# A change to a kernel

A Trainium2 kernel in raw Bass. Each change is traced through the code before it is run; then its result is given, and at the end why.

## The inputs

From the reference program:

~~~python
kernel_name = 'mk_cond_resid_d2_seqx_r8_f7ff6c'
~~~

The reference program's inputs, by name, type and shape:

~~~text
x: float32 [128, 32, 512]
itok_B_78_3631: int32 [128]
itok_B_2_6: int32 [128]
L0_cond_log_dt: float32 [32]
L0_cond_C: float32 [32, 64, 2]
L0_cond_log_A_real: float32 [32, 64]
L0_cond_A_imag: float32 [32, 64]
L0_cond_D: float32 [32]
L1_cond_W_gate: float32 [1376, 512]
L1_cond_W_up: float32 [1376, 512]
L1_cond_W_down: float32 [512, 1376]
L1_cond_A_gate: float32 [1, 16, 16, 512]
L1_cond_B_gate: float32 [1, 16, 1376, 16]
L1_cond_A_up: float32 [1, 16, 16, 512]
L1_cond_B_up: float32 [1, 16, 1376, 16]
L1_cond_A_down: float32 [1, 16, 16, 1376]
L1_cond_B_down: float32 [1, 16, 512, 16]
~~~

## The kernel

This version passes the check below.

~~~python
from contextlib import ExitStack
import concourse.bass as bass
from concourse import mybir
F32 = mybir.dt.float32
F16 = mybir.dt.float16
I32 = mybir.dt.int32
ALU = mybir.AluOpType
ACT = mybir.ActivationFunctionType
P = 128
NB, NH, NL = 128, 32, 512
NST = 64
FF = 1376
R = 16
NAD = 16
KL = NL // P
FT = (FF + P - 1) // P
FLAST = FF - (FT - 1) * P
FH0 = 6 * P
FH1 = FF - FH0
FHS = [FH0, FH1]
CA, CC = 16, 32
KROW = NL + P
NW = 2 * KL * FF + FT * NL
WD0 = 2 * KL * FF
WCH = WD0 // NH
TB = 8
NT = NB // TB
TOK = TB * NH
Q = TOK // P
assert WD0 % NH == 0 and WCH <= NL
S_X, S_W, S_T, S_ACT, S_T2 = 8.0, 256.0, 4.0, 4.0, 2.0
G_SCALE = S_X * S_W
O_SCALE = S_ACT * S_W
assert S_T * S_W == 0.5 * G_SCALE and S_T2 * S_W == 0.5 * O_SCALE
TWO_PI = 6.283185307179586
PI_HI = 6.28125
PI_LO = TWO_PI - PI_HI
LN2 = 0.6931471805599453
LN2_HI = 0.693145751953125
LN2_LO = LN2 - LN2_HI
MAGIC = 12582912.0
EXP_C = [1 / 5040, 1 / 720, 1 / 120, 1 / 24, 1 / 6, 0.5, 1.0, 1.0]
NLA = 2 * KL * R * NAD // 4
NLB = FF // 2
OFF_B = 4 * NLA
OFF_D = OFF_B + 8 * NLB
DPARTS = [("Ad", g, 4 * FT * R) for g in range(4)] + [("Bd", blk, NL) for blk in range(2)]
def build(nc, xt, wall, lora, par, dvec, length, adapter, out):
    ctx = ExitStack()
    with ctx:
        def sb(name, shape, dt):
            return ctx.enter_context(nc.sbuf_tensor(name, shape, dt))
        def sem(name):
            return ctx.enter_context(nc.semaphore(name))
        krev = nc.dram_tensor("krev", [NH, KROW], F32, kind="Internal").ap()
        a_scr = nc.dram_tensor("a_scr", [NAD, P, 2, 2 * KL * R], F16, kind="Internal").ap()
        b_scr = nc.dram_tensor("b_scr", [NAD, 3, R, 2, FF], F16, kind="Internal").ap()
        ad_scr = nc.dram_tensor("ad_scr", [NAD, P, 2, FT * R], F16, kind="Internal").ap()
        bd_scr = nc.dram_tensor("bd_scr", [NAD, 2, R, 2, NL], F16, kind="Internal").ap()
        w_hi = sb("w_hi", [P, NW], F16)
        w_lo = sb("w_lo", [P, NW], F16)
        x1 = sb("x1", [P, KL, NH, NB], F32)
        up_lora = sb("up_lora", [P, 4 * 2 * FF], F16)
        b_half = [up_lora[:, 0:8 * FH0].rearrange("p (j g f) -> p j g f", j=4, g=2),
                  up_lora[:, 8 * FH0:8 * FF].rearrange("p (j g f) -> p j g f", j=4, g=2)]
        a_buf = sb("a_buf", [P, TB, 2, KL, 2 * R], F16)
        ad_buf = sb("ad_buf", [P, TB, 2, FT, R], F16)
        down_lora = sb("down_lora", [P, 2 * FT * R * TB], F16)
        bd_buf = down_lora[:, 0:Q * 2 * NL].rearrange("p (q e n) -> p q e n", q=Q, e=2)
        xstage = sb("xstage", [P, 2, 2, KL, TB, NH], F16)
        wring = sb("wring", [P, 4, NL], F32)
        act_hl = sb("act_hl", [P, FT, 2, TOK], F16)
        s_ring = act_hl[:, :, :, :].rearrange("p m e t -> p (m e t)")[:, 0:4 * 2 * NL].bitcast(F32)\
            .rearrange("p (s n) -> p s n", s=4)
        toep = xstage[:, 1].rearrange("p e k b h -> p (e k b h)").bitcast(F32).rearrange("p (s n) -> p s n", s=2)
        t_mov = sb("t_mov", [P, 2, 2, Q, P], F16)
        sg = sb("sg", [P, 2, TOK], F32)
        af = sb("af", [P, 2, TOK], F32)
        out_sb = sb("out_sb", [P, Q, NL], F32)
        mask = sg[:].rearrange("p a n -> p (a n)").rearrange("p (k b) -> p k b", k=KL)
        ym = out_sb
        sel = sb("sel", [P, Q * 2, R], F32)
        val = sb("val", [P, Q * 2, 3, R], F16)
        tt = sb("tt", [P, Q * 2, 2, 3 * R], F16)
        t2 = sb("t2", [P, Q, P], F16)
        t2a = sb("t2a", [P, Q, P], F16)
        ident = sb("ident", [P, P], F16)
        ident_x = sb("ident_x", [P, P], F16)
        pair_sel = sb("pair_sel", [P, 2], F32)
        half_pi = sb("half_pi", [P, 1], F32)
        adapter_sb = sb("adapter_sb", [1, NB], I32)
        wf = [w_hi[:, :].bitcast(F32), w_lo[:, :].bitcast(F32)]
        NE = CA + CC + 1
        NX = NH * NE
        def tmp(i, n0, shape):
            n = 1
            for s in shape:
                n *= s
            v = wf[i][:, n0:n0 + n]
            if len(shape) == 2:
                v = v.rearrange("p (a b) -> p a b", a=shape[0])
            return v
        theta = tmp(0, 0, [NH, NE])
        turns = tmp(0, NX, [NH, NE])
        sin_t = tmp(0, 2 * NX, [NH, NE])
        cos_t = tmp(0, 3 * NX, [NH, NE])
        mag_t = tmp(0, 4 * NX, [NH, NE])
        FAC1, STEP, FAC2 = slice(0, CA), CA, slice(CA + 1, NE)
        abs_t = tmp(1, 0, [NH, NE])
        fac2 = tmp(1, NX, [NH, CC])
        g1 = tmp(1, 2 * NX, [NH, CA])
        g2 = tmp(1, 2 * NX + NH * CA, [NH, CA])
        ksb = tmp(1, 2 * NX + 2 * NH * CA + NH * CC, [NH, CC])
        at1 = 2 * NX + 2 * NH * CA + 2 * NH * CC
        lags = wf[1][:, at1:at1 + NE]
        ioti = wf[1][:, at1 + 64:at1 + 64 + KL * NB]
        leni = wf[1][:, at1 + 64 + KL * NB:at1 + 64 + KL * NB + NB].bitcast(I32)
        lenf = wf[1][:, at1 + 64 + KL * NB + NB:at1 + 64 + KL * NB + 2 * NB]
        at1 += 64 + KL * NB + 2 * NB
        zrow = wf[1][0:NH, at1:at1 + P]
        onehot = wf[1][0:1, at1 + P:at1 + P + CA]
        dval = wf[1][0:1, at1 + P + CA:at1 + P + CA + NH]
        small0 = at1 + P + CA + NH
        s0 = [0]
        def col(n=NH):
            s0[0] += n
            assert small0 + s0[0] <= NW // 2
            return wf[1][:, small0 + s0[0] - n:small0 + s0[0]]
        params = col(5 * NH)
        ex_in = params[:, 0:2 * NH]
        a_im, c_re, c_im = [params[:, i * NH:(i + 1) * NH] for i in (2, 3, 4)]
        ex_k, ex_r, ex_p, ex_o = [col(2 * NH) for _ in range(4)]
        a_re, d_re, d_im, e_re, e_im, w_re, w_im, den, ct_re, ct_im, u1, u2, coef_p, coef_q = \
            [col() for _ in range(14)]
        ps = ctx.enter_context(nc.psum_tensor("ps", [P, 8, 512], F32))
        s_par = sem("s_par")
        s_x = sem("s_x")
        s_pool = sem("s_pool")
        s_v = sem("s_v")
        s_a = sem("s_a")
        s_k = sem("s_k")
        s_kd = sem("s_kd")
        assert FT % 2 == 1
        HB = 4
        HT = 8
        B_AT = (2,4)
        SPLIT_AT = {2: (0, 1), 3: (2,), 4: (3, 4), 5: (5,), 6: (6,), 7: (7, 8), 8: (9,), 9: (10,)}
        PIECE_AT = {0: 0, 1: 1, 2: 2, 3: 3, 5: 4, 6: 5}
        assert NH // HT * 2 == 8
        s_s = [sem(f"s_s{i}") for i in range(HB)]
        s_r = sem("s_r")
        s_w = [sem(f"s_w{i}") for i in range(HB)]
        s_y = sem("s_y")
        s_ym = sem("s_ym")
        s_x1 = sem("s_x1")
        s_wh = sem("s_wh")
        s_wl = sem("s_wl")
        s_ai = [sem(f"s_ai{i}") for i in range(4)]
        s_ah0 = sem("s_ah0")
        s_al0 = sem("s_al0")
        s_as = sem("s_as")
        s_bi = [sem(f"s_bi{i}") for i in range(2)]
        s_bh = sem("s_bh")
        s_bl = sem("s_bl")
        s_bs = [sem(f"s_bs{i}") for i in range(2)]
        s_di = [sem(f"s_di{i}") for i in range(2)]
        s_dh = sem("s_dh")
        s_dl = sem("s_dl")
        s_ds = [sem(f"s_ds{i}") for i in range(2)]
        s_mag = sem("s_mag")
        s_ga = sem("s_ga")
        s_gb = [sem(f"s_gb{i}") for i in range(2)]
        s_gad = sem("s_gad")
        s_gbd = sem("s_gbd")
        s_xh = sem("s_xh")
        s_xl = sem("s_xl")
        s_ta = sem("s_ta")
        s_tt = sem("s_tt")
        s_tp = sem("s_tp")
        s_tm = sem("s_tm")
        s_sel = sem("s_sel")
        s_val = sem("s_val")
        s_t2h = sem("s_t2h")
        s_gu = sem("s_gu")
        s_sg = sem("s_sg")
        s_af = sem("s_af")
        s_ah = sem("s_ah")
        s_al = sem("s_al")
        s_d = sem("s_d")
        s_t2 = sem("s_t2")
        s_t2p = sem("s_t2p")
        s_t2a = sem("s_t2a")
        s_acc = sem("s_acc")
        s_ev0 = sem("s_ev0")
        s_ev1 = sem("s_ev1")
        s_out = sem("s_out")
        def wait(eng, s, v):
            if not isinstance(v, int) or v > 0:
                eng.wait_ge(s, v)
        block = ctx.enter_context(nc.Block())
        NPAR = 4
        def parts(flat, n):
            return flat[:, 0:2 * n].bitcast(F32), flat[:, 2 * n:3 * n], flat[:, 3 * n:4 * n]
        def piece_a(i):
            return parts(up_lora[:, 2 * FF * i:2 * FF * (i + 1)], NLA)
        def piece_b(blk):
            return parts(up_lora[:, 2 * FF * blk:2 * FF * (blk + 1)], NLB)
        def piece_d(i):
            flat = down_lora[:, :] if i % 2 else ad_buf[:].rearrange("p b e k r -> p (b e k r)")
            return parts(flat, DPARTS[i][2])
        OFF = [OFF_D + sum(n for _, _, n in DPARTS[:i]) for i in range(len(DPARTS))]
        STORES = [sum({"Ad": 2, "Bd": 4}[DPARTS[k][0]] for k in range(i % 2, i + 1, 2)) for i in range(len(DPARTS))]
        V_STEP = {}
        V_KSB = [0]
        def vector_part_a(dve, v):
            n = [0]
            def step(ins, name=None):
                n[0] += 1
                ins.then_inc(s_v, 1)
                dve.wait_ge(s_v, n[0])
                if name:
                    V_STEP[name] = n[0]
            def exp_poly(x, k, r, p, o):
                step(v.tensor_scalar(k, x, 1 / LN2, -125.0, ALU.mult, ALU.max))
                step(v.tensor_scalar(k, k, 126.0, MAGIC, ALU.min, ALU.add))
                step(v.tensor_scalar(k, k, MAGIC, None, ALU.subtract))
                step(v.scalar_tensor_tensor(r, k, -LN2_HI, x, ALU.mult, ALU.add))
                step(v.scalar_tensor_tensor(r, k, -LN2_LO, r, ALU.mult, ALU.add))
                step(v.tensor_scalar(p, r, EXP_C[0], None, ALU.mult))
                for c in EXP_C[1:-1]:
                    step(v.scalar_tensor_tensor(p, p, c, r, ALU.add, ALU.mult))
                step(v.tensor_scalar(o.bitcast(I32), k, 127.0, 8388608.0, ALU.add, ALU.mult))
                step(v.scalar_tensor_tensor(o, p, 1.0, o, ALU.add, ALU.mult))
            def bc(x, m):
                return x.unsqueeze(2).to_broadcast([x.shape[0], NH, m])
            dve.wait_ge(s_par, 16 * NPAR)
            exp_poly(ex_in, ex_k, ex_r, ex_p, ex_o)
            dt = ex_o[:, 0:NH]
            step(v.tensor_scalar(a_re, ex_o[:, NH:2 * NH], -1.0, None, ALU.mult))
            step(v.tensor_tensor(d_re, a_re, dt, ALU.mult), "d_re")
            step(v.tensor_tensor(d_im, a_im, dt, ALU.mult))
            dve.wait_ge(s_pool, 13)
            lagb = lags.unsqueeze(1).to_broadcast([P, NH, NE])
            step(v.tensor_tensor(theta, bc(d_im, NE), lagb, ALU.mult))
            step(v.tensor_scalar(turns, theta, 1 / TWO_PI, MAGIC, ALU.mult, ALU.add))
            step(v.tensor_scalar(turns, turns, MAGIC, None, ALU.subtract))
            step(v.scalar_tensor_tensor(theta, turns, -PI_HI, theta, ALU.mult, ALU.add))
            step(v.scalar_tensor_tensor(theta, turns, -PI_LO, theta, ALU.mult, ALU.add))
            step(v.tensor_scalar(theta, theta, 3.1415925, -3.1415925, ALU.min, ALU.max), "theta")
            step(v.scalar_tensor_tensor(abs_t, theta, -1.0, theta, ALU.mult, ALU.max), "abs_theta")
            step(v.tensor_tensor(u1, a_re, a_re, ALU.mult))
            step(v.tensor_tensor(u2, a_im, a_im, ALU.mult))
            step(v.tensor_tensor(u1, u1, u2, ALU.add))
            step(v.reciprocal(den, u1))
            exp_poly(d_re, ex_k[:, 0:NH], ex_r[:, 0:NH], ex_p[:, 0:NH], ex_o[:, 0:NH])
            dve.wait_ge(s_a, 4)
            step(v.tensor_tensor(e_re, ex_o[:, 0:NH], cos_t[:, :, STEP], ALU.mult))
            step(v.tensor_tensor(e_im, ex_o[:, 0:NH], sin_t[:, :, STEP], ALU.mult))
            step(v.tensor_scalar(e_re, e_re, 1.0, None, ALU.subtract))
            step(v.tensor_tensor(u1, e_re, a_re, ALU.mult))
            step(v.tensor_tensor(u2, e_im, a_im, ALU.mult))
            step(v.tensor_tensor(u1, u1, u2, ALU.add))
            step(v.tensor_tensor(w_re, u1, den, ALU.mult))
            step(v.tensor_tensor(u1, e_im, a_re, ALU.mult))
            step(v.tensor_tensor(u2, e_re, a_im, ALU.mult))
            step(v.tensor_tensor(u1, u1, u2, ALU.subtract))
            step(v.tensor_tensor(w_im, u1, den, ALU.mult))
            step(v.tensor_tensor(u1, c_re, w_re, ALU.mult))
            step(v.tensor_tensor(u2, c_im, w_im, ALU.mult))
            step(v.tensor_tensor(ct_re, u1, u2, ALU.subtract))
            step(v.tensor_tensor(u1, c_re, w_im, ALU.mult))
            step(v.tensor_tensor(u2, c_im, w_re, ALU.mult))
            step(v.tensor_tensor(ct_im, u1, u2, ALU.add))
            top, low = slice(0, NST), slice(NST, 2 * NST)
            step(v.tensor_scalar(coef_p[top], ct_re[top], 2.0, None, ALU.mult))
            step(v.tensor_scalar(coef_p[low], ct_im[low], -2.0, None, ALU.mult))
            step(v.tensor_scalar(coef_q[top], ct_im[top], -2.0, None, ALU.mult))
            step(v.tensor_scalar(coef_q[low], ct_re[low], -2.0, None, ALU.mult))
            step(v.tensor_tensor(g1, bc(coef_p, CA), cos_t[:, :, FAC1], ALU.mult))
            step(v.tensor_tensor(g2, bc(coef_q, CA), sin_t[:, :, FAC1], ALU.mult))
            step(v.tensor_tensor(g1, g1, g2, ALU.add))
            step(v.tensor_tensor(g1, g1, mag_t[:, :, FAC1], ALU.mult))
            dve.wait_ge(s_a, 5)
            step(v.tensor_tensor(fac2, mag_t[:, :, FAC2], sin_t[:, :, FAC2], ALU.mult), "factors")
            step(v.tensor_copy(lenf, leni))
            step(v.tensor_tensor(mask, lenf.unsqueeze(1).to_broadcast([P, KL, NB]),
                                 ioti.rearrange("p (k b) -> p k b", k=KL), ALU.is_gt))
            step(v.memset(pair_sel[:], 0.0))
            for b in range(4):
                step(v.memset(pair_sel[32 * b:32 * b + 32, b % 2:b % 2 + 1], 1.0))
            dve.wait_ge(s_k, 1)
            step(v.tensor_copy(ksb[0:CA, 0:16].rearrange("p h c -> p (h c)"), ps[0:CA, 4, :]))
            V_KSB[0] = n[0]
        @block.vector
        def _(dve):
            v = nc.vector
            vector_part_a(dve, v)
            def head(h, j):
                dve.wait_ge(s_y, h + 1)
                v.tensor_tensor(ym[:, j % 2, :], ps[:, j % 2, :], mask.rearrange("p k b -> p (k b)"),
                                ALU.mult).then_inc(s_ym, 1)
                dve.wait_ge(s_wh, h + 1)
                v.scalar_tensor_tensor(w_lo[:, bass.ds(h * WCH, WCH)], wring[:, j % HB, 0:WCH], S_W,
                                       w_hi[:, bass.ds(h * WCH, WCH)], ALU.mult, ALU.subtract).then_inc(s_wl, 1)
                xs = x1[:, :, bass.ds(h, 1), :].rearrange("p k a b -> p k (a b)")
                dve.wait_ge(s_ym, h + 1)
                v.tensor_tensor(xs, xs, ym[:, j % 2, :].rearrange("p (k b) -> p k b", k=KL),
                                ALU.add).then_inc(s_x1, 1)
            def piece_b_lo(g, blk):
                raw, hi, lo = piece_b(blk)
                dve.wait_ge(s_bh, g * 2 + blk + 1)
                v.scalar_tensor_tensor(lo, raw, S_W, hi, ALU.mult, ALU.subtract).then_inc(s_bl, 1)
            dve.wait_ge(s_x, 16 * (NH // HB))
            with dve.Fori(0, NH // HT) as g:
                for j in range(HT):
                    head(g * HT + j, j)
                    if j in B_AT:
                        piece_b_lo(g, B_AT.index(j))
            dve.wait_ge(s_x1, NH)
            def stage_lo(t, par):
                dve.wait_ge(s_xh, t + 1)
                for k in range(KL):
                    v.scalar_tensor_tensor(xstage[:, par, 1, k].rearrange("p b h -> p h b"),
                                           x1[:, k, :, bass.ds(t * TB, TB)], S_X,
                                           xstage[:, par, 0, k].rearrange("p b h -> p h b"),
                                           ALU.mult, ALU.subtract).then_inc(s_xl, 1)
            def lora_pairs(t):
                dve.wait_ge(s_ta, t + 1)
                for b in range(4):
                    rows = slice(32 * b, 32 * b + 32)
                    v.tensor_scalar(sel[rows].rearrange("p (q g) r -> p q (g r)", q=Q),
                                    ps[rows, 7, 0:Q * P].rearrange("p (q n) -> p q n", q=Q)
                                    [:, :, 2 * R * b:2 * R * b + 2 * R],
                                    S_T / G_SCALE, None, ALU.mult).then_inc(s_sel, 1)
                dve.wait_ge(s_sel, (t + 1) * 4)
                v.tensor_copy(val[:, :, 0, :], sel[:]).then_inc(s_val, 1)
                v.tensor_copy(val[:, :, 2, :], sel[:]).then_inc(s_val, 1)
                dve.wait_ge(s_val, t * 3 + 2)
                v.scalar_tensor_tensor(val[:, :, 1, :], sel[:], 1.0, val[:, :, 0, :], ALU.mult,
                                       ALU.subtract).then_inc(s_val, 1)
                dve.wait_ge(s_val, t * 3 + 3)
                wait(dve, s_tp, t)
                for j in range(2):
                    v.tensor_scalar(tt[:, :, j, :], val[:].rearrange("p n e r -> p n (e r)"),
                                    pair_sel[:, j:j + 1], None, ALU.mult).then_inc(s_tt, 1)
            def lora_down(t):
                dve.wait_ge(s_d, (t + 1) * FT)
                wait(dve, s_t2p, t)
                for b in range(4):
                    rows = slice(32 * b, 32 * b + 32)
                    v.tensor_scalar(t2[rows, :, 2 * R * b:2 * R * b + R], ps[rows, 4:6, R * b:R * b + R],
                                    S_T2 / O_SCALE, None, ALU.mult).then_inc(s_t2h, 1)
                dve.wait_ge(s_t2h, (t + 1) * 4)
                for b in range(4):
                    rows = slice(32 * b, 32 * b + 32)
                    v.scalar_tensor_tensor(t2[rows, :, 2 * R * b + R:2 * R * (b + 1)],
                                           ps[rows, 4:6, R * b:R * b + R], S_T2 / O_SCALE,
                                           t2[rows, :, 2 * R * b:2 * R * b + R],
                                           ALU.mult, ALU.subtract).then_inc(s_t2, 1)
            def down_turned(t):
                dve.wait_ge(s_t2p, t + 1)
                wait(dve, s_acc, t)
                v.tensor_copy(t2a[:], ps[:, 6, 0:P].bitcast(F16).rearrange("p (q n) -> p q n", q=Q))\
                    .then_inc(s_t2a, 1)
            def evacuate(t):
                dve.wait_ge(s_acc, t + 1)
                wait(dve, s_out, t * 16)
                v.tensor_scalar(out_sb[:, 1, :], ps[:, 3, :], 1 / O_SCALE, None, ALU.mult).then_inc(s_ev1, 1)
            def block_act(t, par, m):
                n = t * FT + m
                turn = (par + m) % 2
                rows = slice(0, min(P, FF - m * P))
                dve.wait_ge(s_sg, n + 1)
                v.scalar_tensor_tensor(af[rows, turn], ps[rows, turn, TOK:2 * TOK], S_ACT / G_SCALE,
                                       sg[rows, turn], ALU.mult, ALU.mult).then_inc(s_af, 1)
                dve.wait_ge(s_ah, n + 1)
                v.tensor_tensor(act_hl[rows, m, 1], af[rows, turn], act_hl[rows, m, 0],
                                ALU.subtract).then_inc(s_al, 1)
            def piece_d_lo(i):
                raw, hi, lo = piece_d(i)
                dve.wait_ge(s_dh, i + 1)
                v.scalar_tensor_tensor(lo, raw, S_W, hi, ALU.mult, ALU.subtract).then_inc(s_dl, 1)
            def down_lo(m):
                dve.wait_ge(s_wh, NH + m + 1)
                v.scalar_tensor_tensor(w_lo[:, WD0 + m * NL:WD0 + (m + 1) * NL], wring[:, m % HB, :], S_W,
                                       w_hi[:, WD0 + m * NL:WD0 + (m + 1) * NL], ALU.mult,
                                       ALU.subtract).then_inc(s_wl, 1)
            def tile(t, par, first, last):
                for m in range(FT):
                    block_act(t, par, m)
                    if first and m in PIECE_AT:
                        piece_d_lo(PIECE_AT[m])
                    for d in SPLIT_AT.get(m, ()) if first else ():
                        down_lo(d)
                    if m == 0 and not first:
                        lora_down(t - 1)
                    if m == 1 and not first:
                        down_turned(t - 1)
                    if m == 2 and not first:
                        evacuate(t - 1)
                    if m == 3 and not last:
                        stage_lo(t + 1, 1 - par)
                    if m == 6 and not last:
                        lora_pairs(t + 1)
            stage_lo(0, 0)
            lora_pairs(0)
            tile(0, 0, True, False)
            with dve.Fori(0, (NT - 2) // 2) as g:
                tile(g * 2 + 1, 1, False, False)
                tile(g * 2 + 2, 0, False, False)
            tile(NT - 1, 1, False, True)
            lora_down(NT - 1)
            down_turned(NT - 1)
            evacuate(NT - 1)
        @block.scalar
        def _(act):
            s = nc.scalar
            def piece_a_hi(i):
                raw, hi, _ = piece_a(i)
                act.wait_ge(s_ai[i], 16)
                s.activation(hi, raw, ACT.Copy, scale=S_W).then_inc(s_ah0, 1)
                act.wait_ge(s_ah0, 2 * i + 1)
                s.activation(raw, raw, ACT.Copy, scale=S_W).then_inc(s_ah0, 1)
            def piece_b_hi(g, blk, first):
                raw, hi, _ = piece_b(blk)
                act.wait_ge(s_bi[blk], 16 * (g + 1))
                if not first:
                    act.wait_ge(s_bs[blk], 16 * 3 * g)
                s.activation(hi, raw, ACT.Copy, scale=S_W).then_inc(s_bh, 1)
            top, low = slice(0, NST), slice(NST, 2 * NST)
            act.wait_ge(s_mag, 1)
            s.activation(mag_t, mag_t, ACT.Exp).then_inc(s_a, 1)
            act.wait_ge(s_v, V_STEP["theta"])
            s.activation(sin_t[:, :, 0:CA + 1], theta[:, :, 0:CA + 1], ACT.Sin).then_inc(s_a, 1)
            s.activation(sin_t[low, :, FAC2], theta[low, :, FAC2], ACT.Sin).then_inc(s_a, 1)
            act.wait_ge(s_v, V_STEP["abs_theta"])
            s.activation(cos_t[:, :, 0:CA + 1], abs_t[:, :, 0:CA + 1], ACT.Sin, bias=half_pi[:, 0:1],
                         scale=-1.0).then_inc(s_a, 1)
            s.activation(sin_t[top, :, FAC2], abs_t[top, :, FAC2], ACT.Sin, bias=half_pi[top, 0:1],
                         scale=-1.0).then_inc(s_a, 1)
            for i in range(4):
                piece_a_hi(i)
            def head(g, j, first):
                h = g * HT + j
                act.wait_ge(s_s[j % HB], 16 * (2 * g + j // HB + 1))
                if not first:
                    act.wait_ge(s_y, h - 1)
                s.activation(toep[:, j % 2, :], s_ring[:, j % HB, ::-1], ACT.Copy).then_inc(s_r, 1)
                act.wait_ge(s_w[j % HB], 16 * (2 * g + j // HB + 1))
                s.activation(w_hi[:, bass.ds(h * WCH, WCH)], wring[:, j % HB, 0:WCH], ACT.Copy, scale=S_W)\
                    .then_inc(s_wh, 1)
            def heads(g, first):
                for j in range(HT):
                    head(g, j, first and j < 2)
                    if j in B_AT:
                        piece_b_hi(g, B_AT.index(j), first)
            act.wait_ge(s_k, 1)
            s.activation(ksb[0:CA, 16:32].rearrange("p h c -> p (h c)"), ps[0:CA, 5, :], ACT.Copy).then_inc(s_a, 1)
            act.wait_ge(s_kd, 32)
            heads(0, True)
            with act.Fori(1, NH // HT) as g:
                heads(g, False)
            def stage_hi(t, par):
                if par == 0 and isinstance(t, int):
                    act.wait_ge(s_x1, NH)
                    act.wait_ge(s_wl, NH)
                else:
                    wait(act, s_acc, t - 1)
                s.activation(xstage[:, par, 0].rearrange("p k b h -> p k h b"),
                             x1[:, :, :, bass.ds(t * TB, TB)], ACT.Copy, scale=S_X).then_inc(s_xh, 1)
            def pairs_turned(t, par):
                act.wait_ge(s_tp, t + 1)
                wait(act, s_gu, (t - 1) * FT)
                s.activation(t_mov[0:3 * 2 * R, par].rearrange("p g q n -> p (g q n)"),
                             ps[0:3 * 2 * R, 6, 0:2 * P].bitcast(F16), ACT.Copy).then_inc(s_tm, 1)
            def evacuate(t):
                act.wait_ge(s_acc, t + 1)
                wait(act, s_out, t * 16)
                s.activation(out_sb[:, 0, :], ps[:, 2, :], ACT.Copy, scale=1 / O_SCALE).then_inc(s_ev0, 1)
            def block_act(t, par, m):
                n = t * FT + m
                turn = (par + m) % 2
                rows = slice(0, min(P, FF - m * P))
                act.wait_ge(s_gu, n + 1)
                wait(act, s_af, n - 1)
                s.activation(sg[rows, turn], ps[rows, turn, 0:TOK], ACT.Silu, scale=1 / G_SCALE).then_inc(s_sg, 1)
                act.wait_ge(s_af, n + 1)
                wait(act, s_d, n + 1 - FT)
                s.activation(act_hl[rows, m, 0], af[rows, turn], ACT.Copy).then_inc(s_ah, 1)
            def piece_d_hi(i):
                raw, hi, _ = piece_d(i)
                act.wait_ge(s_di[i % 2], 16 * (i // 2 + 1))
                if i >= 2:
                    act.wait_ge(s_ds[i % 2], 16 * STORES[i - 2])
                s.activation(hi, raw, ACT.Copy, scale=S_W).then_inc(s_dh, 1)
            def down_hi(m):
                act.wait_ge(s_w[m % HB], 16 * (NH // HB + m // HB + 1))
                s.activation(w_hi[:, WD0 + m * NL:WD0 + (m + 1) * NL], wring[:, m % HB, :], ACT.Copy,
                             scale=S_W).then_inc(s_wh, 1)
            def tile(t, par, first, last):
                for m in range(FT):
                    block_act(t, par, m)
                    if first and m in PIECE_AT:
                        piece_d_hi(PIECE_AT[m])
                    for d in SPLIT_AT.get(m, ()) if first else ():
                        down_hi(d)
                    if m == 2 and not first:
                        evacuate(t - 1)
                    if m == 3 and not last:
                        stage_hi(t + 1, 1 - par)
                    if m == 8 and not last:
                        pairs_turned(t + 1, 1 - par)
            stage_hi(0, 0)
            pairs_turned(0, 0)
            tile(0, 0, True, False)
            with act.Fori(0, (NT - 2) // 2) as g:
                tile(g * 2 + 1, 1, False, False)
                tile(g * 2 + 2, 0, False, False)
            tile(NT - 1, 1, False, True)
            evacuate(NT - 1)
        @block.tensor
        def _(pe):
            mm = nc.tensor.matmul
            pe.wait_ge(s_v, V_STEP["factors"])
            for h in range(NH):
                c0 = CC * (h % 16)
                mm(ps[0:CA, 4 + h // 16, c0:c0 + CC], g1[:, h, :], fac2[:, h, :],
                   start=(h % 16 == 0), stop=False, skip_group_check=True)
            for i in range(2):
                last = mm(ps[0:CA, 4 + i, CC - 1::CC], onehot, dval[:, 16 * i:16 * i + 16],
                          start=False, stop=True, skip_group_check=True)
            last.then_inc(s_k, 1)
            def head(h, j, first):
                pe.wait_ge(s_r, h + 1)
                if not first:
                    pe.wait_ge(s_ym, h - 1)
                for lk in range(KL):
                    for mk in range(lk + 1):
                        last = mm(ps[:, j % 2, lk * P:(lk + 1) * P], toep[:, j % 2, (lk - mk) * P:(lk - mk + 1) * P],
                                  x1[:, mk, bass.ds(h, 1), :].rearrange("p a b -> p (a b)"),
                                  start=(mk == 0), stop=(mk == lk))
                last.then_inc(s_y, 1)
            pe.wait_ge(s_x, 16 * (NH // HB))
            for j in range(HB):
                head(j, j, j < 2)
            with pe.Fori(1, NH // HB) as g:
                for j in range(HB):
                    head(g * HB + j, j, False)
            def lora_a(t, par):
                pe.wait_ge(s_xl, (t + 1) * KL)
                pe.wait_ge(s_ga, 16 * TB * (t + 1))
                wait(pe, s_tt, t * 2)
                if isinstance(t, int) and t == 0:
                    pe.wait_ge(s_wl, NH)
                for q in range(Q):
                    for k in range(KL):
                        for xe, ae in ((0, 0), (0, 1), (1, 0)):
                            last = mm(ps[:, 7, q * P:(q + 1) * P],
                                      xstage[:, par, xe, k, 4 * q:4 * q + 4, :].rearrange("p b h -> p (b h)"),
                                      a_buf[:, 4 * q:4 * q + 4, ae, k, :],
                                      start=(k == 0 and xe == 0 and ae == 0), stop=(k == KL - 1 and xe == 1))
                last.then_inc(s_ta, 1)
            def turn_pairs(t):
                pe.wait_ge(s_tt, (t + 1) * 2)
                wait(pe, s_t2a, t - 1)
                for g in range(2):
                    for q in range(Q):
                        last = nc.tensor.transpose(ps[0:3 * 2 * R, 6, (g * Q + q) * 64:(g * Q + q) * 64 + 64].bitcast(F16),
                                                   tt[:, q * 2 + g].rearrange("p j n -> p (j n)"), ident[:])
                last.then_inc(s_tp, 1)
            def gate_up(t, par, m, between=None):
                n = t * FT + m
                turn = (par + m) % 2
                f = min(P, FF - m * P)
                wait(pe, s_af, n - 1)
                if m * P == 0:
                    pe.wait_ge(s_gb[0], 16 * TB * (t + 1))
                if m * P == FH0:
                    pe.wait_ge(s_gb[1], 16 * TB * (t + 1))
                half = 1 if m * P >= FH0 else 0
                fo = m * P - half * FH0
                for g in range(2):
                    o = ps[0:f, turn, g * TOK:(g + 1) * TOK]
                    for k in range(KL):
                        c0 = (g * KL + k) * FF + m * P
                        for we, xe in ((0, 0), (0, 1), (1, 0)):
                            w = (w_hi, w_lo)[we]
                            mm(o, w[:, c0:c0 + f], xstage[:, par, xe, k].rearrange("p b h -> p (b h)"),
                               start=(k == 0 and we == 0 and xe == 0), stop=False)
                    if m == 0 and g == 0:
                        if between is not None:
                            between()
                        pe.wait_ge(s_tm, t + 1)
                    for j in range(4):
                        last = mm(ps[0:f, turn, g * TOK + 64 * j:g * TOK + 64 * j + 64],
                                  b_half[half][0:3 * 2 * R, j, g, fo:fo + f],
                                  t_mov[0:3 * 2 * R, par, g, j // 2, 64 * (j % 2):64 * (j % 2) + 64],
                                  start=False, stop=(j == 3))
                last.then_inc(s_gu, 1)
            def down(t, m):
                kf = min(P, FF - m * P)
                pe.wait_ge(s_al, t * FT + m + 1)
                if isinstance(t, int) and t == 0:
                    pe.wait_ge(s_wl, NH + m + 1)
                if m == 0:
                    pe.wait_ge(s_gad, 16 * TB * (t + 1))
                    wait(pe, s_ev0, t)
                    wait(pe, s_ev1, t)
                    wait(pe, s_t2, t * 4)
                for q in range(Q):
                    w = slice(WD0 + m * NL, WD0 + (m + 1) * NL)
                    for ae, we in ((0, 0), (0, 1), (1, 0)):
                        a = act_hl[0:kf, m, ae, q * P:(q + 1) * P]
                        first = m == 0 and ae == 0 and we == 0
                        mm(ps[:, 2 + q, :], a, (w_hi, w_lo)[we][0:kf, w], start=first, stop=False)
                        last = mm(ps[:, 4 + q, 0:4 * R], a, ad_buf[0:kf, 4 * q:4 * q + 4, we, m, :],
                                  start=first, stop=(m == FT - 1 and ae == 1))
                last.then_inc(s_d, 1)
            def turn_down(t):
                pe.wait_ge(s_t2, (t + 1) * 4)
                wait(pe, s_tm, t + 1)
                for q in range(Q):
                    last = nc.tensor.transpose(ps[:, 6, q * 64:q * 64 + 64].bitcast(F16), t2[:, q, :], ident[:])
                last.then_inc(s_t2p, 1)
            def finish(t, par):
                pe.wait_ge(s_t2a, t + 1)
                pe.wait_ge(s_gbd, 16 * TB * (t + 1))
                for q in range(Q):
                    for e in range(2):
                        mm(ps[:, 2 + q, :], t2a[:, q, :], bd_buf[:, q, e, :], start=False, stop=False)
                    for k in range(KL):
                        for e in range(2):
                            last = mm(ps[:, 2 + q, k * P:(k + 1) * P], xstage[:, par, e, k, 4 * q:4 * q + 4, :].rearrange("p b h -> p (b h)"),
                                      ident_x[:], start=False, stop=(k == KL - 1 and e == 1))
                last.then_inc(s_acc, 1)
            def tile(t, par, first, last):
                for m in range(FT):
                    gate_up(t, par, m, (lambda: turn_pairs(0)) if first and m == 0 else None)
                    if not first:
                        if m == 0:
                            down(t - 1, FT - 1)
                        if m == 1:
                            turn_down(t - 1)
                        if m == 2:
                            finish(t - 1, 1 - par)
                    if m == 6 and not last:
                        lora_a(t + 1, 1 - par)
                    if m == 8 and not last:
                        turn_pairs(t + 1)
                    for d in (DOWN_AT_0 if first else DOWN_AT).get(m, ()):
                        down(t, d)
            DOWN_AT_0 = {8: (0, 1, 2, 3, 4), 9: (5, 6, 7), 10: (8, 9)}
            DOWN_AT = {4: (0, 1, 2), 5: (3, 4), 6: (5,), 7: (6,), 8: (7,), 9: (8,), 10: (9,)}
            lora_a(0, 0)
            tile(0, 0, True, False)
            with pe.Fori(0, (NT - 2) // 2) as g:
                tile(g * 2 + 1, 1, False, False)
                tile(g * 2 + 2, 0, False, False)
            tile(NT - 1, 1, False, True)
            down(NT - 1, FT - 1)
            turn_down(NT - 1)
            finish(NT - 1, 1)
        @block.sync
        def _(sp):
            sp.dma_start(params, par).then_inc(s_par, 16)
            sp.dma_start(dval, dvec.unsqueeze(0)).then_inc(s_par, 16)
            sp.dma_start(leni, length.partition_broadcast(P)).then_inc(s_par, 16)
            sp.dma_start(adapter_sb[:], adapter).then_inc(s_par, 16)
            for i in range(4):
                sp.dma_start(piece_a(i)[0], lora[:, NLA * i:NLA * (i + 1)]).then_inc(s_ai[i], 16)
            for q in range(NH // HB):
                sp.dma_start(x1[:, :, q * HB:(q + 1) * HB, :],
                             xt[:, q].rearrange("p k (h b) -> p k h b", h=HB)).then_inc(s_x, 16)
            for i in range(4):
                sp.wait_ge(s_al0, i + 1)
                for e, src in enumerate(piece_a(i)[1:]):
                    sp.dma_start(a_scr[4 * i:4 * i + 4, :, e, :].rearrange("a p n -> p a n"),
                                 src.rearrange("p (a n) -> p a n", a=4)).then_inc(s_as, 16)
            def indices(t):
                return [sp.value_load(adapter_sb[:, bass.ds(t * TB + j, 1)], min_val=0, max_val=NAD - 1)
                        for j in range(TB)]
            def fetch_a(t, idx):
                wait(sp, s_ta, t)
                for j, a in enumerate(idx):
                    sp.dma_start(a_buf[:, j].rearrange("p e k n -> p e (k n)"),
                                 a_scr[bass.ds(a, 1)].squeeze(0)).then_inc(s_ga, 16)
            sp.wait_ge(s_pool, 1)
            sp.dma_start(krev[:, NL:KROW], zrow).then_inc(s_kd, 16)
            adapters = indices(0)
            sp.wait_ge(s_v, V_KSB[0])
            sp.wait_ge(s_a, 6)
            sp.dma_start(krev[:, 0:NL].rearrange("h (a c) -> a h c", a=CA), ksb[0:CA]).then_inc(s_kd, 16)
            sp.wait_ge(s_kd, 32)
            def head_loads(h, slot, first):
                slot = slot % HB
                if not first:
                    sp.wait_ge(s_r, h - HB + 1)
                sp.dma_start(s_ring[:, slot, :], strip(h)).then_inc(s_s[slot], 16)
                if not first:
                    sp.wait_ge(s_wl, h - HB + 1)
                sp.dma_start(wring[:, slot, 0:WCH], wall[:, bass.ds(h * WCH, WCH)]).then_inc(s_w[slot], 16)
            def strip(h):
                return bass.AP(krev.tensor, h * KROW, [[1, P], [1, NL]])
            def load_b(g, blk, first):
                src = lora[:, bass.ds(g * NLB + OFF_B + 4 * NLB * blk, NLB)]
                if not first:
                    sp.wait_ge(s_bl, g * 2 + blk - 1)
                sp.dma_start(piece_b(blk)[0], src).then_inc(s_bi[blk], 16)
            def store_b(g, blk):
                _, hi, lo = piece_b(blk)
                col = g * NLB
                sp.wait_ge(s_bl, g * 2 + blk + 1)
                for e, src in ((2, lo), (1, hi), (0, hi)):
                    dst = bass.AP(b_scr.tensor, col + (24 * blk + e) * R * 2 * FF,
                                  [[3 * R * 2 * FF, 8], [2 * FF, R], [1, NLB]])
                    sp.dma_start(dst, src).then_inc(s_bs[blk], 16)
            def heads(g, first):
                for j in range(HT):
                    head_loads(g * HT + j, j, first and j < HB)
                    if first and j == 1:
                        sp.wait_ge(s_as, 16 * 8)
                        load_b(g, 0, True)
                        load_b(g, 1, True)
                    if first and j == HB - 1:
                        fetch_a(0, adapters)
                    if j in (0, 2) and not first:
                        store_b(g - 1, j // 2)
                    if j in (1, 3) and not first:
                        load_b(g, j // 2, False)
            heads(0, True)
            with sp.Fori(1, NH // HT) as g:
                heads(g, False)
            for blk in range(2):
                store_b(NH // HT - 1, blk)
            for blk in range(2):
                sp.wait_ge(s_bs[blk], 16 * 3 * 4)
            def fetch_b(t, idx, half, prev):
                if prev:
                    sp.wait_ge(s_gu, (t - 1) * FT + (FH0 // P if half == 0 else FT))
                f0 = FH0 * half
                for j, a in enumerate(idx):
                    r0 = 3 * R * (j % 2)
                    sp.dma_start(b_half[half][r0:r0 + 3 * R, j // 2],
                                 b_scr[bass.ds(a, 1), :, :, :, f0:f0 + FHS[half]]
                                 .rearrange("a e r g f -> (a e r) g f")).then_inc(s_gb[half], 16)
            def fetch_down(t, idx, prev):
                if prev:
                    sp.wait_ge(s_d, t * FT)
                else:
                    for i in (4, 5):
                        sp.wait_ge(s_ds[i % 2], 16 * STORES[i])
                for j, a in enumerate(idx):
                    sp.dma_start(ad_buf[:, j].rearrange("p e k n -> p e (k n)"),
                                 ad_scr[bass.ds(a, 1)].squeeze(0)).then_inc(s_gad, 16)
                if prev:
                    sp.wait_ge(s_acc, t)
                for j, a in enumerate(idx):
                    r0 = 2 * R * (j % 4)
                    sp.dma_start(bd_buf[r0:r0 + 2 * R, j // 4],
                                 bd_scr[bass.ds(a, 1)].rearrange("a e r g f -> (a e r) g f")).then_inc(s_gbd, 16)
            def load_down(m):
                sp.wait_ge(s_wl, NH + m + 1 - HB)
                sp.dma_start(wring[:, m % HB, :], wall[:, WD0 + m * NL:WD0 + (m + 1) * NL])\
                    .then_inc(s_w[m % HB], 16)
            def store(t):
                sp.wait_ge(s_ev0, t + 1)
                sp.wait_ge(s_ev1, t + 1)
                sp.dma_start(out[bass.ds(t * TOK, TOK), :].rearrange("(q p) n -> p q n", q=Q), out_sb[:])\
                    .then_inc(s_out, 16)
            fetch_b(0, adapters, 0, False)
            for m in range(HB):
                load_down(m)
            fetch_b(0, adapters, 1, False)
            second = indices(1)
            fetch_a(1, second)
            for m in range(HB, FT):
                load_down(m)
            fetch_down(0, adapters, False)
            fetch_b(1, second, 0, True)
            fetch_b(1, second, 1, True)
            fetch_down(1, second, True)
            with sp.Fori(2, NT) as t:
                idx = indices(t)
                store(t - 2)
                fetch_a(t, idx)
                fetch_b(t, idx, 0, True)
                fetch_b(t, idx, 1, True)
                fetch_down(t, idx, True)
            store(NT - 2)
            store(NT - 1)
            sp.wait_ge(s_out, 16 * NT)
        @block.gpsimd
        def _(pool):
            g = nc.gpsimd
            g.memset(zrow, 0.0).then_inc(s_pool, 1)
            g.iota(lags[:, 0:CA], [[-CC, CA]], base=CC * (CA - 1), channel_multiplier=0,
                   allow_small_or_imprecise_dtypes=True).then_inc(s_pool, 1)
            g.iota(lags[:, FAC2], [[-1, CC]], base=CC - 1, channel_multiplier=0,
                   allow_small_or_imprecise_dtypes=True).then_inc(s_pool, 1)
            g.memset(lags[:, STEP:STEP + 1], 1.0).then_inc(s_pool, 1)
            g.iota(ioti.rearrange("p (k b) -> p k b", k=KL), [[P, KL], [0, NB]], base=0, channel_multiplier=1,
                   allow_small_or_imprecise_dtypes=True).then_inc(s_pool, 1)
            g.memset(onehot, 0.0).then_inc(s_pool, 1)
            g.memset(ident[:], 0.0).then_inc(s_pool, 1)
            g.memset(ident_x[:], 0.0).then_inc(s_pool, 1)
            g.memset(tt[:], 0.0).then_inc(s_pool, 1)
            g.memset(t2[:], 0.0).then_inc(s_pool, 1)
            pool.wait_ge(s_pool, 10)
            g.memset(onehot[:, CA - 1:CA], 1.0).then_inc(s_pool, 1)
            for m, v in ((ident, 1.0), (ident_x, O_SCALE / S_X)):
                g.affine_select(out=m[:], in_=m[:], compare_op=ALU.not_equal, fill=v, base=0,
                                pattern=[[-1, P]], channel_multiplier=1).then_inc(s_pool, 1)
            g.memset(half_pi[:], TWO_PI / 4).then_inc(s_pool, 1)
            pool.wait_ge(s_v, V_STEP["d_re"])
            g.tensor_tensor(mag_t, d_re.unsqueeze(2).to_broadcast([P, NH, NE]),
                            lags.unsqueeze(1).to_broadcast([P, NH, NE]), ALU.mult).then_inc(s_mag, 1)
            for i in range(4):
                raw, hi, lo = piece_a(i)
                pool.wait_ge(s_ah0, 2 * (i + 1))
                g.tensor_tensor(lo, raw, hi, ALU.subtract).then_inc(s_al0, 1)
            def load_d(i):
                pool.dma_start(piece_d(i)[0], lora[:, OFF[i]:OFF[i] + DPARTS[i][2]]).then_inc(s_di[i % 2], 16)
            pool.wait_ge(s_y, 22)
            for i in range(2):
                load_d(i)
            for i in range(len(DPARTS)):
                kind, part, _ = DPARTS[i]
                _, hi, lo = piece_d(i)
                pool.wait_ge(s_dl, i + 1)
                if i + 2 < len(DPARTS):
                    load_d(i + 2)
                for e, src in enumerate((hi, lo)):
                    if kind == "Ad":
                        pool.dma_start(ad_scr[4 * part:4 * part + 4, :, e, :].rearrange("a p n -> p a n"),
                                       src.rearrange("p (a n) -> p a n", a=4)).then_inc(s_ds[i % 2], 16)
                    else:
                        for d in range(2):
                            pool.dma_start(bd_scr[8 * part:8 * part + 8, d, :, e, :], src)\
                                .then_inc(s_ds[i % 2], 16)
def kernel(x, itok_B_78_3631, itok_B_2_6, L0_cond_log_dt, L0_cond_C, L0_cond_log_A_real, L0_cond_A_imag, L0_cond_D,
           L1_cond_W_gate, L1_cond_W_up, L1_cond_W_down, L1_cond_A_gate, L1_cond_B_gate, L1_cond_A_up,
           L1_cond_B_up, L1_cond_A_down, L1_cond_B_down):
    import numpy as np
    import concourse.bacc as bacc
    from concourse.bass_utils import run_bass_kernel_spmd
    def arr(a):
        return np.asarray(a)
    xt = arr(x).transpose(2, 1, 0).reshape(KL, P, NH // 4, 4 * NB).transpose(1, 2, 0, 3)
    wall = np.zeros((P, NW), np.float32)
    for g, w in enumerate((L1_cond_W_gate, L1_cond_W_up)):
        wall[:, g * KL * FF:(g + 1) * KL * FF] = arr(w).T.reshape(KL, P, FF).transpose(1, 0, 2).reshape(P, KL * FF)
    wd = np.zeros((FT * P, NL), np.float32)
    wd[:FF] = arr(L1_cond_W_down).T
    wall[:, WD0:] = wd.reshape(FT, P, NL).transpose(1, 0, 2).reshape(P, FT * NL)
    a_gu = np.stack([arr(L1_cond_A_gate)[0], arr(L1_cond_A_up)[0]])
    a_gu = a_gu.reshape(2, NAD, R, KL, P).transpose(4, 1, 3, 0, 2).reshape(P, 4, NLA)
    parts = [a_gu[:, i] for i in range(4)]
    b_t = [arr(b)[0].transpose(0, 2, 1).reshape(NAD * R, FF) for b in (L1_cond_B_gate, L1_cond_B_up)]
    parts += [b_t[gu][blk * P:(blk + 1) * P] for blk in range(2) for gu in range(2)]
    ad = np.zeros((NAD, R, FT * P), np.float32)
    ad[:, :, :FF] = arr(L1_cond_A_down)[0]
    ad = ad.reshape(NAD, R, FT, P).transpose(3, 0, 2, 1).reshape(P, 4, 4 * FT * R)
    parts += [ad[:, g] for g in range(4)]
    bd = arr(L1_cond_B_down)[0].transpose(0, 2, 1).reshape(NAD * R, NL)
    parts += [bd[:P], bd[P:]]
    c = arr(L0_cond_C)
    par = [np.broadcast_to(arr(L0_cond_log_dt), (NST, NH)), arr(L0_cond_log_A_real).T, arr(L0_cond_A_imag).T,
           c[:, :, 0].T, c[:, :, 1].T]
    par = np.tile(np.concatenate(par, axis=1), (2, 1))
    ins = {
        "xt": xt, "wall": wall, "lora": np.concatenate(parts, axis=1),
        "par": par, "dvec": arr(L0_cond_D),
        "length": arr(itok_B_78_3631), "adapter": arr(itok_B_2_6).reshape(1, NB),
    }
    nc = bacc.Bacc("TRN2", target_bir_lowering=False, num_devices=1)
    arrays, aps = {}, {}
    for name, a in ins.items():
        a = np.ascontiguousarray(a)
        arrays[name] = a
        aps[name] = nc.dram_tensor(name, a.shape, mybir.dt.from_np(a.dtype), kind="ExternalInput").ap()
    y = nc.dram_tensor("y", (NB * NH, NL), F32, kind="ExternalOutput").ap()
    build(nc, out=y, **aps)
    r = run_bass_kernel_spmd(nc, [arrays], core_ids=[0])
    return r.results[0]["y"].reshape(NB, NH, NL)
~~~

## The check

Each version is built for the chip and then run in the instruction-level simulator with its race detector on. The run must end, and the outputs must be finite and agree with the reference within bounds. A version can fail by a data race, a semaphore race, a deadlock, NaN or inf, wrong values, a read of memory that it has not written, or a refusal by the build. The simulator fills memory that was never written with NaN and refuses most reads of bytes that still belong to an earlier tile.

## Change 1, to the kernel above

~~~diff
--- before.py
+++ after.py
@@ -44,7 +44,8 @@
 NLB = FF // 2
 OFF_B = 4 * NLA
 OFF_D = OFF_B + 8 * NLB
-DPARTS = [("Ad", g, 4 * FT * R) for g in range(4)] + [("Bd", blk, NL) for blk in range(2)]
+DPARTS = [("Ad", 0, 4 * FT * R), ("Ad", 1, 4 * FT * R), ("Ad", 2, 4 * FT * R), ("Bd", 0, NL),
+          ("Ad", 3, 4 * FT * R), ("Bd", 1, NL)]
 def build(nc, xt, wall, lora, par, dvec, length, adapter, out):
     ctx = ExitStack()
     with ctx:
@@ -145,7 +146,7 @@
         HT = 8
         B_AT = (2,4)
         SPLIT_AT = {2: (0, 1), 3: (2,), 4: (3, 4), 5: (5,), 6: (6,), 7: (7, 8), 8: (9,), 9: (10,)}
-        PIECE_AT = {0: 0, 1: 1, 2: 2, 3: 3, 5: 4, 6: 5}
+        PIECE_AT = {0: 0, 1: 1, 2: 2, 3: 3, 4: 4, 5: 5}
         assert NH // HT * 2 == 8
         s_s = [sem(f"s_s{i}") for i in range(HB)]
         s_r = sem("s_r")
@@ -743,17 +744,20 @@
                     sp.dma_start(b_half[half][r0:r0 + 3 * R, j // 2],
                                  b_scr[bass.ds(a, 1), :, :, :, f0:f0 + FHS[half]]
                                  .rearrange("a e r g f -> (a e r) g f")).then_inc(s_gb[half], 16)
-            def fetch_down(t, idx, prev):
+            def fetch_ad(t, idx, prev):
                 if prev:
                     sp.wait_ge(s_d, t * FT)
                 else:
-                    for i in (4, 5):
+                    for i in (1, 4):
                         sp.wait_ge(s_ds[i % 2], 16 * STORES[i])
                 for j, a in enumerate(idx):
                     sp.dma_start(ad_buf[:, j].rearrange("p e k n -> p e (k n)"),
                                  ad_scr[bass.ds(a, 1)].squeeze(0)).then_inc(s_gad, 16)
+            def fetch_bd(t, idx, prev):
                 if prev:
                     sp.wait_ge(s_acc, t)
+                else:
+                    sp.wait_ge(s_ds[1], 16 * STORES[5])
                 for j, a in enumerate(idx):
                     r0 = 2 * R * (j % 4)
                     sp.dma_start(bd_buf[r0:r0 + 2 * R, j // 4],
@@ -773,19 +777,24 @@
             fetch_b(0, adapters, 1, False)
             second = indices(1)
             fetch_a(1, second)
-            for m in range(HB, FT):
+            for m in range(HB, 7):
                 load_down(m)
-            fetch_down(0, adapters, False)
+            fetch_ad(0, adapters, False)
+            for m in range(7, FT):
+                load_down(m)
             fetch_b(1, second, 0, True)
+            fetch_bd(0, adapters, False)
             fetch_b(1, second, 1, True)
-            fetch_down(1, second, True)
+            fetch_ad(1, second, True)
+            fetch_bd(1, second, True)
             with sp.Fori(2, NT) as t:
                 idx = indices(t)
                 store(t - 2)
                 fetch_a(t, idx)
                 fetch_b(t, idx, 0, True)
                 fetch_b(t, idx, 1, True)
-                fetch_down(t, idx, True)
+                fetch_ad(t, idx, True)
+                fetch_bd(t, idx, True)
             store(NT - 2)
             store(NT - 1)
             sp.wait_ge(s_out, 16 * NT)
@@ -860,9 +869,8 @@
     ad = np.zeros((NAD, R, FT * P), np.float32)
     ad[:, :, :FF] = arr(L1_cond_A_down)[0]
     ad = ad.reshape(NAD, R, FT, P).transpose(3, 0, 2, 1).reshape(P, 4, 4 * FT * R)
-    parts += [ad[:, g] for g in range(4)]
-    bd = arr(L1_cond_B_down)[0].transpose(0, 2, 1).reshape(NAD * R, NL)
-    parts += [bd[:P], bd[P:]]
+    bd = arr(L1_cond_B_down)[0].transpose(0, 2, 1).reshape(2, P, NL)
+    parts += [ad[:, i] if kind == "Ad" else bd[i] for kind, i, _ in DPARTS]
     c = arr(L0_cond_C)
     par = [np.broadcast_to(arr(L0_cond_log_dt), (NST, NH)), arr(L0_cond_log_A_real).T, arr(L0_cond_A_imag).T,
            c[:, :, 0].T, c[:, :, 1].T]
~~~

### Trace

1. The diff, hunk by hunk.
 - `DPARTS` becomes Ad0, Ad1, Ad2, Bd0, Ad3, Bd1. This feeds `OFF`, `STORES`, `piece_d`, `load_d` and the pool store loop, hence `ad_buf`, `down_lora`, `ad_scr`, `bd_scr`, `s_di`, `s_dh`, `s_dl` and `s_ds`.
 - `PIECE_AT` moves piece 4 from block 5 to block 4 and piece 5 from block 6 to block 5, on ScalarE and VectorE.
 - `fetch_down` splits into `fetch_ad` (`s_d`, or `s_ds` through `(1, 4)`; `s_gad`) and `fetch_bd` (`s_acc`, or `s_ds[1]`; `s_gbd`).
 - On the SP queue, `fetch_ad(0)` goes between `load_down(6)` and `load_down(7)`, and `fetch_bd(0)` goes between the two `fetch_b(1, ...)` calls. The loop calls both in the old order.
 - The host packs `lora` in `DPARTS` order.

2. Host packing and sizes. Ad pieces are 4*11*16 = 704 columns and Bd pieces are 512. `OFF` is relative to `OFF_D`: 0, 704, 1408, 2112, 2624, 3328. The host list `ad[:, i] if kind == "Ad" else bd[i]` follows the same order. `bd` has 256 rows, so `reshape(2, P, NL)` gives the old `bd[:P]` and `bd[P:]`. The index `i` there is the part number, as in the pool's `kind, part, _`. Offsets and data agree.

3. Staging regions. Even pieces 0, 2, 4 (Ad0, Ad2, Ad3) use `ad_buf`. Odd pieces 1, 3, 5 (Ad1, Bd0, Bd1) use `down_lora`. Both flats hold 2816 fp16, and 4*704 = 2816, so everything fits. The even side keeps one layout: raw 0:1408, hi 1408:2112, lo 2112:2816.
 The odd side changes layout from piece 1 to piece 3: raw 0:1024, hi 1024:1536, lo 1536:2048. Does loading piece 3 hit bytes of piece 1 that are still in use? `load_d(3)` is issued at i=1 after `pool.wait_ge(s_dl, i + 1)` = 2. VectorE has then read raw 1 and ScalarE did so earlier. The stores of piece 1 read from 1408 up, clear of 0:1024. Hi 3 overlaps the old hi range, and its writer first waits `s_ds[1] >= 16*STORES[1]`. Lo 3 follows hi 3 through `s_dh`. The region is safe.

4. `STORES` by parity. Even: 2, 4, 6. Odd: 2, 2+4 = 6, 6+4 = 10. So `STORES` = [2, 2, 4, 6, 6, 10]. The pool issues two stores per Ad piece and, through e and d, four per Bd piece. Totals are `s_ds[0]` = 96 and `s_ds[1]` = 160.

5. `fetch_ad(0)` waits `s_ds[1] >= 32` and `s_ds[0] >= 96`. It reads `ad_scr` rows written by pieces 0, 1, 2, 4 and overwrites `ad_buf`. Value 96 is the even total, so all stores of 0, 2 and 4 have landed and read out of `ad_buf`. Could the 32 on `s_ds[1]` be made partly of increments from piece 3's stores, while piece 1 is still landing? The Trainium skill on DMA engines warns that two in-flight DMAs sharing a semaphore can fill each other's count.
 The chain runs thus: piece 3 is stored after `s_dl >= 4`. That needs `s_dh >= 4`, and that activation follows `act.wait_ge(s_ds[i % 2], 16 * STORES[i - 2])` = `s_ds[1] >= 32`. Before that point only piece 1's two stores can add, and their sum is exactly 32. No later increment can stand in for them.

6. Engine accesses to `ad_buf` before `fetch_ad(0)`. The piece 4 stores are issued after `s_dl >= 5`. That lo waited `s_dh >= 5`, and the hi waited `s_di[0] >= 48`. The raw load, hi write and lo write all precede the stores whose completion SP awaits. No engine touches `ad_buf` through `piece_d` afterwards, since `load_d(6)` does not exist.

7. `fetch_bd(0)` waits `s_ds[1] >= 16*STORES[5]` = 160, the odd total. Both Bd pieces are odd, so both halves of `bd_scr` have landed, with both d copies. `down_lora` is free for the same reason as in step 6. Eight fetches at `r0` = 0, 32, 64, 96 for each of two q fill all 128 rows before `finish(0)` reads them behind `s_gbd >= 128`.

8. Pieces one block earlier. At m=4 ScalarE waits `s_di[0] >= 48` and `s_ds[0] >= 64`. `load_d(4)` and piece 2's stores are issued by the pool at i=2 after `s_dl >= 3`, which VectorE gives at m=2. At m=5 it waits `s_di[1] >= 48` and `s_ds[1] >= 96`, which follow from pool i=3 after `s_dl >= 4` (m=3). Neither depends on SP's `fetch_ad(0)` or on what SP issues after it. Both engines visit pieces 0 to 5 in order, so the `s_dh` and `s_dl` counts match.

9. Does SP, parked in `fetch_ad(0)`, starve a `down_hi`? Before it, `load_down(4)`, `(5)`, `(6)` wait `s_wl` >= 33, 34, 35, that is lo of blocks 0, 1 (m=2) and 2 (m=3). `fetch_ad(0)` then needs piece 4 at m=4, where the code runs the piece before `SPLIT_AT[4]` = (3, 4). Loads 0 to 6 are already issued, so splits through m=6 never need SP. Afterwards `load_down(7..10)` wait `s_wl` >= 36, 37, 38, 39, given by lo 3, 4 (m=4), 5 (m=5), 6 (m=6). Block 7 is first needed at m=7 and block 10 at m=9. There is no cycle. The `wring` slot reuse waits are unchanged.

10. PE in tile 0. `fetch_b(0)` both halves and `fetch_a(1)` still precede the parked wait, so `gate_up` m=0 and m=6 and `lora_a(1)` are served. `down(0, 0)` at m=8 needs `s_gad >= 128`, issued after m=4's piece. Its `s_wl` need at m=9 is 40 at most, lo 7 of m=7; at m=10 it is 42, lo 9 of m=8. All are reachable.

11. SP after the loads. `fetch_b(1, second, 0, True)` waits `s_gu >= 6`. `fetch_bd(0)` needs piece 5, converted at m=5 and stored by the pool alone. `fetch_b(1, second, 1, True)` waits `s_gu >= 11`, and the last block of tile 0 needs nothing later from SP. In tile 1, m=0 needs `s_gb[0] >= 256`, then `down(0, 10)` brings `s_d` to 11, releasing `fetch_ad(1)`. `finish(0)` at m=2 has its `bd_buf` and raises `s_acc` to 1, releasing `fetch_bd(1)`. `down(1, 0)` at m=4 then meets `s_gad >= 256`. `gate_up` m=6 has `s_gb[1]` already issued. There is no cycle.

12. Loop trips. For t=2 up to 15 the order is `s_d >= 11t`, eight Ad gathers, `s_acc >= t`, eight Bd gathers: the same instruction stream as the old `fetch_down`. The counts at the end are 16*8*16 = 2048 for both semaphores.

13. Registers on SP. `adapters` and `second` hold eight values each. They were already live together up to the old `fetch_down(0, adapters, False)`; now that lasts through one more `fetch_b` half, again with 16 values. The peak of held indices does not grow.

14. Weighing. Layout, counts, buffer reuse and the SP order all close. The riskiest new access is the `ad_scr` read in `fetch_ad(0)` on the partial count `s_ds[1] >= 32`. It is closed by `act.wait_ge(s_ds[i % 2], 16 * STORES[i - 2])`, which keeps piece 3's stores behind piece 1's completion. The forecast is a pass.

Verdict before the run: it passes the check (chance of passing: 93 in 100).

### Result

The version passed the check.

## Why change 1 passed

A near version failed with a data race:

~~~text
RaceCondition: Single-core race (core 0)
WRITE(ad_buf) without proper synchronization with prior op READ(ad_buf) which is DVE instruction #219, but this WRITE is only synchronized with DVE instructions through #208. The current op is SDMA packets on HWDGE queue of SP (qSPDynamicHW) engines 0,1,2,3,4,5,6,7,8,9,10,11,12,13,14,15 (#161 on engine 0).
[cut]
~~~

From that version to this one:

~~~diff
--- before.py
+++ after.py
@@ -45,5 +45,6 @@
 OFF_B = 4 * NLA
 OFF_D = OFF_B + 8 * NLB
-DPARTS = [("Ad", g, 4 * FT * R) for g in range(4)] + [("Bd", blk, NL) for blk in range(2)]
+DPARTS = [("Ad", 0, 4 * FT * R), ("Ad", 1, 4 * FT * R), ("Ad", 2, 4 * FT * R), ("Bd", 0, NL),
+          ("Ad", 3, 4 * FT * R), ("Bd", 1, NL)]
 def build(nc, xt, wall, lora, par, dvec, length, adapter, out):
     ctx = ExitStack()
@@ -146,5 +147,5 @@
         B_AT = (2,4)
         SPLIT_AT = {2: (0, 1), 3: (2,), 4: (3, 4), 5: (5,), 6: (6,), 7: (7, 8), 8: (9,), 9: (10,)}
-        PIECE_AT = {0: 0, 1: 1, 2: 2, 3: 3, 5: 4, 6: 5}
+        PIECE_AT = {0: 0, 1: 1, 2: 2, 3: 3, 4: 4, 5: 5}
         assert NH // HT * 2 == 8
         s_s = [sem(f"s_s{i}") for i in range(HB)]
@@ -748,5 +749,5 @@
                     sp.wait_ge(s_d, t * FT)
                 else:
-                    for i in (2, 3):
+                    for i in (1, 4):
                         sp.wait_ge(s_ds[i % 2], 16 * STORES[i])
                 for j, a in enumerate(idx):
@@ -757,6 +758,5 @@
                     sp.wait_ge(s_acc, t)
                 else:
-                    for i in (4, 5):
-                        sp.wait_ge(s_ds[i % 2], 16 * STORES[i])
+                    sp.wait_ge(s_ds[1], 16 * STORES[5])
                 for j, a in enumerate(idx):
                     r0 = 2 * R * (j % 4)
@@ -870,7 +870,6 @@
     ad[:, :, :FF] = arr(L1_cond_A_down)[0]
     ad = ad.reshape(NAD, R, FT, P).transpose(3, 0, 2, 1).reshape(P, 4, 4 * FT * R)
-    parts += [ad[:, g] for g in range(4)]
-    bd = arr(L1_cond_B_down)[0].transpose(0, 2, 1).reshape(NAD * R, NL)
-    parts += [bd[:P], bd[P:]]
+    bd = arr(L1_cond_B_down)[0].transpose(0, 2, 1).reshape(2, P, NL)
+    parts += [ad[:, i] if kind == "Ad" else bd[i] for kind, i, _ in DPARTS]
     c = arr(L0_cond_C)
     par = [np.broadcast_to(arr(L0_cond_log_dt), (NST, NH)), arr(L0_cond_log_A_real).T, arr(L0_cond_A_imag).T,
~~~

The weak point is that staging follows index parity: `piece_d` uses `down_lora` for odd `i` and `ad_buf` for even `i`. `ad_buf` is also the target of `fetch_ad`. In the near version `DPARTS` was still Ad0 to Ad3, Bd0, Bd1, so piece 4 (Bd0) staged through `ad_buf`. Its `fetch_ad(0)` waited only `for i in (2, 3)`, which is 64 on both `s_ds` semaphores. That proves the Ad scratch is complete but says nothing about piece 4. The SP gather could then overwrite `ad_buf` while VectorE read piece 4's raw and hi there. The message names WRITE(ad_buf) by SP against a READ by DVE #219, ordered only through #208; #219 is likely `piece_d_lo(4)`.

In the passing version the even pieces are Ad0, Ad2, Ad3, and `for i in (1, 4)` waits 32 on `s_ds[1]` and 96 on `s_ds[0]`. The 96 is the even total, so piece 4's load, conversion, subtraction and stores are all finished before the gather. The 32 covers Ad1 alone, because piece 3's hi waits for it first. Bd1, still in progress, stages in `down_lora`. The deciding rule comes from the code: the wait must cover the last user of the buffer as well as the last producer of the data. The Trainium skill adds that only the full DMA count means landed.

The trace in hindsight. The forecast was right. Step 6 decided it: the piece 4 stores that SP awaits follow its load, hi and lo, and no engine touches `ad_buf` through `piece_d` afterwards. Step 5 supplied the counts, 96 on `s_ds[0]` and 32 on `s_ds[1]`, and rightly showed that piece 3 cannot fill the 32. Recounted: `STORES` is [2, 2, 4, 6, 6, 10], and the late `load_down` waits are 36 to 39.

Step 14 ranks the `ad_scr` read as riskiest; the near run failed instead on `ad_buf` reuse, which step 6 had closed. Step 13 on registers partly rests on how the builder allocates them; the build's success settles it. The pass also settles the SP ordering doubts of steps 9 to 11 in the simulator; a chip was not run.

To carry over. When a refill is moved ahead of some staging pieces, list by index parity which pieces still pass through the refilled buffer, and check that the wait covers the last of them as well as the data being fetched.
